# A change to a kernel

A Trainium2 kernel in raw Bass. Each change is traced through the code before it is run; then its result is given, and at the end why.

## The inputs

The reference program's inputs, by name, type and shape:

~~~text
L0_attn_a_x: float32 [32, 256, 128]
L0_attn_a_Wq: float32 [128, 128]
L0_attn_a_Wk: float32 [128, 128]
L0_attn_a_Wv: float32 [128, 128]
L0_attn_a_Wo: float32 [128, 128]
L0_attn_b_W_in: float32 [128, 512]
L0_attn_b_conv_w: float32 [256, 1, 4]
L0_attn_b_conv_b: float32 [256]
L0_attn_b_W_xproj: float32 [256, 32]
L0_attn_b_W_dt: float32 [256, 256]
L0_attn_b_b_dt: float32 [256]
L0_attn_b_A_log: float32 [256, 16]
L0_attn_b_Dp: float32 [256]
L0_attn_b_W_out: float32 [256, 128]
L0_ffn_W_r: float32 [128, 128]
L0_ffn_W_k: float32 [128, 128]
L0_ffn_W_v: float32 [128, 128]
L0_ffn_mu_r: float32 [128]
L0_ffn_mu_k: float32 [128]
~~~

## The kernel

This version passes the check below. Parts that the changes do not touch are left out, as marked.

~~~python
from contextlib import ExitStack
import concourse.bass as bass
from concourse import mybir
P = 128
SEQ = 256
NSEQ = 32
SU = 2
UC = SU * SEQ
TU = UC // P
NU = NSEQ // SU
H, HD = 16, 8
HE = HD + 1
DI = 2
NS = 16
HEAD = 2
TAPS = 4
LN_EPS, ATT_EPS = 1e-5, 1e-12
F32, BF16 = mybir.dt.float32, mybir.dt.bfloat16
ALU = mybir.AluOpType
ACT = mybir.ActivationFunctionType
AX_X = mybir.AxisListType.X
LAYERS = ("att", "ffn1", "mamba", "ffn2")
BROWS = (0, 32, 64)
NB = BROWS[-1] + NS
EXP_LN_SET = 6
def over_units(eng, body):
    body(0, 0, True, False)
    body(1, 1, False, False)
    with eng.Fori(0, (NU - 4) // 2) as i:
        body(i * 2 + 2, 0, False, False)
        body(i * 2 + 3, 1, False, False)
    body(NU - 2, 0, False, False)
    body(NU - 1, 1, False, True)
def is_unit(u):
    return not isinstance(u, int) or u < NU
def after(eng, sem, count):
    if not isinstance(count, int) or count > 0:
        eng.wait_ge(sem, count)
class Weights:
    def __init__(self, nc, ctx, layer, shapes):
        self.tensors = {name: ctx.enter_context(nc.sbuf_tensor(name, shape, F32)) for name, shape in shapes.items()}
        self.loaded = ctx.enter_context(nc.semaphore(f"{layer}_weights_loaded"))
        self.loads = 0
    def __getitem__(self, name):
        return self.tensors[name]
    def load(self, queue, destination, source):
        queue.dma_start(destination, source).then_inc(self.loaded, 16)
        self.loads += 1
    def await_on(self, eng):
        eng.wait_ge(self.loaded, 16 * self.loads)
class Memory:
    def __init__(self, nc, ctx, layer):
        self.nc, self.ctx, self.layer = nc, ctx, layer
    def sb(self, name, shape, dtype=F32):
        return self.ctx.enter_context(self.nc.sbuf_tensor(f"{self.layer}_{name}", shape, dtype))
    def ps(self, name, shape, dtype=F32):
        return self.ctx.enter_context(self.nc.psum_tensor(f"{self.layer}_{name}", shape, dtype))
    def sem(self, name):
        return self.ctx.enter_context(self.nc.semaphore(f"{self.layer}_{name}"))
def unit_cols(x_res, u, c0=0, c1=UC):
    return x_res[:, bass.ds(u, 1), c0:c1].rearrange("p o c -> p (o c)")
class Front:
    def __init__(self, nc, m, x_res, consts):
        self.nc, self.x_res, self.consts = nc, x_res, consts
        self.stats = m.sb("stats", [P, TU, 6])
# ... lines 66 to 70 left out
        self.ps_t = m.ps("ps_t", [P, UC])
# ... lines 72 to 78 left out
    def vector_stats(self, dve, u):
        nc = self.nc
        after(dve, self.mean_ready, u)
        for j in range(TU):
            op = nc.vector.bn_stats(self.stats[:, j, :], unit_cols(self.x_res, u, j * P, (j + 1) * P))
        op.then_inc(self.stats_ready, 1)
        dve.wait_ge(self.stats_ready, u + 1)
        after(dve, self.shift_ready, u)
        nc.vector.memset(self.pad[:], 0.0)
        for j in range(TU):
            op = nc.vector.bn_aggr(self.mean_var[:, j, :], self.stats[:, j, :])
        op.then_inc(self.mean_ready, 1)
    def gpsimd_rstd(self, pool, u):
# ... lines 92 to 95 left out
        nc.gpsimd.tensor_tensor(self.neg_mean[:], self.mean_var[:, :, 0], c["neg_one"][:],
                                ALU.mult).then_inc(self.eps_ready, 1)
        after(pool, self.xn_ready, u)
        pool.wait_ge(self.eps_ready, u + 1)
# ... lines 100 to 102 left out
        nc.gpsimd.tensor_tensor(self.shift[:], self.neg_mean[:], self.rstd[:],
                                ALU.mult).then_inc(self.shift_ready, 1)
    def scalar_normalise(self, act, u):
        nc = self.nc
        act.wait_ge(self.shift_ready, u + 1)
        after(act, self.xn_transposed, u)
        for j in range(TU):
            op = nc.scalar.activation(self.xn[:, j * P:(j + 1) * P],
                                      unit_cols(self.x_res, u, j * P, (j + 1) * P), ACT.Identity,
                                      bias=self.shift[:, j:j + 1], scale=self.rstd[:, j:j + 1])
        op.then_inc(self.xn_ready, 1)
    def tensor_transpose(self, pe, u):
        nc = self.nc
        pe.wait_ge(self.xn_ready, u + 1)
        for j in range(TU):
            op = nc.tensor.transpose(self.ps_t[:, j * P:(j + 1) * P], self.xn[:, j * P:(j + 1) * P],
                                     self.consts["ident"][:])
        op.then_inc(self.xn_transposed, 1)
def seqs(ap):
    return ap.rearrange("p (s t) -> p s t", s=SU)
def ffn_layer(nc, layer, x_res, consts, weights, out_dram):
    wr, wk, wv, mu_r, mu_k = (weights[n] for n in ("wr", "wk", "wv", "mu_r", "mu_k"))
    with ExitStack() as ctx:
        m = Memory(nc, ctx, layer)
        front = Front(nc, m, x_res, consts)
# ... lines 128 to 136 left out
        xt_ready = m.sem("xt_ready")
# ... lines 138 to 146 left out
        x_ready = m.sem("x_ready")
# ... lines 148 to 150 left out
        def _(sp):
            if out_dram is not None:
                with sp.Fori(0, NU) as u:
                    sp.wait_ge(x_ready, u + 1)
                    sp.dma_start(unit_cols(out_dram, u), unit_cols(x_res, u)).then_inc(stored, 16)
                sp.wait_ge(stored, 16 * NU)
        @block.gpsimd
        def _(pool):
            nc.gpsimd.memset(xt[:, :, :, 0:1], 0.0).then_inc(zero_ready, 1)
            pool.wait_ge(zero_ready, 1)
            def difference(u, par):
                pool.wait_ge(xt_ready, u + 1)
                nc.gpsimd.tensor_tensor(seqs(diff[:, par, :]), xt[:, par, :, 1:SEQ + 1], xt[:, par, :, 0:SEQ],
                                        ALU.subtract).then_inc(diff_ready, 1)
            front.gpsimd_rstd(pool, 0)
            difference(0, 0)
            front.gpsimd_rstd(pool, 1)
            def body(u, par, first, last):
                if is_unit(u + 2):
                    front.gpsimd_rstd(pool, u + 2)
                if not last:
                    difference(u + 1, 1 - par)
            over_units(pool, body)
        @block.vector
        def _(dve):
            front.vector_stats(dve, 0)
            weights.await_on(dve)
            def gate(u, par):
                dve.wait_ge(tanh_ready, u + 1)
                dve.wait_ge(v_ready, u + 1)
                after(dve, x_ready, u)
                nc.vector.scalar_tensor_tensor(gated[:], tanh_r[:, par, :], 1.0, ps_v[:], ALU.add,
                                               ALU.mult).then_inc(gated_ready, 1)
                dve.wait_ge(gated_ready, u + 1)
                nc.vector.scalar_tensor_tensor(unit_cols(x_res, u), gated[:], 0.5, unit_cols(x_res, u),
                                               ALU.mult, ALU.add).then_inc(x_ready, 1)
            front.vector_stats(dve, 1)
            def body(u, par, first, last):
                if is_unit(u + 2):
                    front.vector_stats(dve, u + 2)
                dve.wait_ge(diff_ready, u + 1)
                after(dve, rk_ready, u)
                nc.vector.scalar_tensor_tensor(seqs(xr[:]), seqs(diff[:, par, :]), mu_r[:], xt[:, par, :, 0:SEQ],
                                               ALU.mult, ALU.add)
                nc.vector.scalar_tensor_tensor(seqs(xk[:]), seqs(diff[:, par, :]), mu_k[:], xt[:, par, :, 0:SEQ],
                                               ALU.mult, ALU.add).then_inc(mix_ready, 1)
                if not first:
                    gate(u - 1, 1 - par)
            over_units(dve, body)
            gate(NU - 1, 1)
        @block.tensor
        def _(pe):
            front.tensor_transpose(pe, 0)
            weights.await_on(pe)
            def gate(u, par):
                pe.wait_ge(k_act_ready, u + 1)
                for j in range(TU):
                    op = nc.tensor.matmul(ps_v[:, j * P:(j + 1) * P], k_act[:, par, j * P:(j + 1) * P], wv[:],
                                          start=True, stop=True)
                op.then_inc(v_ready, 1)
            def body(u, par, first, last):
                if not last:
                    pe.wait_ge(xt_ready, u + 1)
                    front.tensor_transpose(pe, u + 1)
                if not first:
                    after(pe, gated_ready, u - 1)
                    gate(u - 1, 1 - par)
                after(pe, tanh_ready, u)
                after(pe, relu_ready, u)
                pe.wait_ge(mix_ready, u + 1)
                nc.tensor.matmul(ps_k[:], wk[:], xk[:], start=True, stop=True).then_inc(k_ready, 1)
                for j in range(TU):
                    op = nc.tensor.matmul(ps_r[:, j * P:(j + 1) * P], xr[:, j * P:(j + 1) * P], wr[:],
                                          start=True, stop=True)
                op.then_inc(rk_ready, 1)
            over_units(pe, body)
            pe.wait_ge(gated_ready, NU - 1)
            gate(NU - 1, 1)
        @block.scalar
        def _(act):
            def copy_xt(u, par):
                act.wait_ge(front.xn_transposed, u + 1)
                after(act, mix_ready, u - 1)
                nc.scalar.copy(xt[:, par, :, 1:SEQ + 1], seqs(front.ps_t[:])).then_inc(xt_ready, 1)
            act.wait_ge(zero_ready, 1)
            front.scalar_normalise(act, 0)
            copy_xt(0, 0)
            front.scalar_normalise(act, 1)
            def body(u, par, first, last):
                if not last:
                    copy_xt(u + 1, 1 - par)
                if is_unit(u + 2):
                    front.scalar_normalise(act, u + 2)
                act.wait_ge(k_ready, u + 1)
                nc.scalar.activation(relu_k[:], ps_k[:], ACT.Relu).then_inc(relu_ready, 1)
                act.wait_ge(relu_ready, u + 1)
                after(act, v_ready, u - 1)
                nc.scalar.activation(k_act[:, par, :], relu_k[:], ACT.Square).then_inc(k_act_ready, 1)
                act.wait_ge(rk_ready, u + 1)
                after(act, gated_ready, u - 1)
                nc.scalar.activation(tanh_r[:, par, :], ps_r[:], ACT.Tanh, scale=0.5).then_inc(tanh_ready, 1)
            over_units(act, body)
def attention_layer(nc, layer, x_res, consts, weights, x_head, x_rest):
    TS = SEQ // P
    HB = 4
    NBK = 2
    HS = HB * NBK
    NSL = H // HS
    BC = HB * HD * HE
    D = H * HD
    with ExitStack() as ctx:
        m = Memory(nc, ctx, layer)
        front = Front(nc, m, x_res, consts)
        ps_qkv = m.ps("ps_qkv", [P, TS, 512])
        ps_sum = m.ps("ps_sum", [P, 2, NBK, 512])
        ps_o = m.ps("ps_o", [P, UC])
        w_qkv, w_o = weights["w_qkv"], weights["w_o"]
        triangle, ones = m.sb("triangle", [P, P]), m.sb("ones", [P, P])
        att_eps = m.sb("att_eps", [P, 1])
        xt = m.sb("xt", [P, 2, UC])
        neg_qk, exp_qk = m.sb("neg_qk", [P, TS, 2 * D]), m.sb("exp_qk", [P, TS, 2 * D])
        qk = m.sb("qk", [P, 2, TS, 2 * D])
        v_one = m.sb("v_one", [P, 2, TS, H, HE])
        kv = m.sb("kv", [P, 2, TS, H, HD, HE])
        prod = m.sb("prod", [P, 2, H, HD, HE])
        num_den = m.sb("num_den", [P, TS, H, HE])
        inv_den = m.sb("inv_den", [P, TS, H])
        att = m.sb("att", [P, 2, TU, D])
        att_t = m.sb("att_t", [P, UC])
        constants_ready = m.sem("constants_ready")
        xt_ready = m.sem("xt_ready")
        qkv_ready, neg_ready, v_ready, exp_ready, qk_ready = (
            m.sem(n) for n in ("qkv_ready", "neg_ready", "v_ready", "exp_ready", "qk_ready"))
        kv_ready = m.sem("kv_ready")
        sum_ready, prod_ready = m.sem("sum_ready"), m.sem("prod_ready")
        reduced, inv_ready, att_ready = (
            m.sem(n) for n in ("reduced", "inv_ready", "att_ready"))
        att_transposed, att_t_ready, out_ready, x_ready = (
            m.sem(n) for n in ("att_transposed", "att_t_ready", "out_ready", "x_ready"))
        block = ctx.enter_context(nc.Block())
        @block.gpsimd
        def _(pool):
            nc.gpsimd.memset(att_eps[:], ATT_EPS)
            nc.gpsimd.memset(v_one[:, :, :, :, HD:HE], 1.0)
            nc.gpsimd.memset(ones[:], 1.0)
            nc.gpsimd.memset(triangle[:], 1.0).then_inc(constants_ready, 1)
            pool.wait_ge(constants_ready, 1)
            nc.gpsimd.affine_select(out=triangle[:], in_=triangle[:], compare_op=ALU.is_ge, fill=0.0, base=0,
                                    pattern=[[1, P]], channel_multiplier=-1).then_inc(constants_ready, 1)
            def outer(u, s):
                pool.wait_ge(v_ready, 2 * u + s + 1)
                pool.wait_ge(qk_ready, 2 * u + s + 1)
                for t in range(TS):
                    after(pool, sum_ready, (2 * u + s - 1) * TS * NSL)
                    k = qk[:, s, t, D:2 * D].rearrange("p (h d) -> p h d", h=H).unsqueeze(3)
                    v = v_one[:, s, t].unsqueeze(2)
                    nc.gpsimd.tensor_tensor(kv[:, s, t], k.broadcast_to([P, H, HD, HE]),
                                            v.broadcast_to([P, H, HD, HE]), ALU.mult).then_inc(kv_ready, 1)
            front.gpsimd_rstd(pool, 0)
            front.gpsimd_rstd(pool, 1)
            outer(0, 0)
            def body(u, par, first, last):
                outer(u, 1)
                if is_unit(u + 2):
                    front.gpsimd_rstd(pool, u + 2)
                if not last:
                    outer(u + 1, 0)
            over_units(pool, body)
        @block.vector
        def _(dve):
            def features(u, s):
                q = 2 * u + s
                dve.wait_ge(exp_ready, q + 1)
                after(dve, kv_ready, (q - 1) * TS)
                nc.vector.scalar_tensor_tensor(qk[:, s], ps_qkv[:, :, 0:2 * D], 0.0, exp_qk[:], ALU.max,
                                               ALU.add).then_inc(qk_ready, 1)
            def multiply(u, s, t, n):
                dve.wait_ge(sum_ready, ((2 * u + s) * TS + t) * NSL + n + 1)
                sums = ps_sum[:, n % 2, :, 0:BC].rearrange("p b (x e) -> p b x e", e=HE)
                q = qk[:, s, t, n * HS * HD:(n + 1) * HS * HD].rearrange("p (b x) -> p b x", b=NBK)
                out = prod[:, t, n * HS:(n + 1) * HS].rearrange("p (b h) d e -> p b (h d) e", b=NBK)
                nc.vector.tensor_tensor(out, sums, q.unsqueeze(3).broadcast_to([P, NBK, HB * HD, HE]),
                                        ALU.mult).then_inc(prod_ready, 1)
            def reduce(u, s, t):
                dve.wait_ge(prod_ready, ((2 * u + s) * TS + t + 1) * NSL)
                after(dve, att_ready, 2 * u + s)
                nc.vector.tensor_reduce(num_den[:, t], prod[:, t].rearrange("p h d e -> p h e d"), AX_X,
                                        ALU.add).then_inc(reduced, 1)
            def divide(u, s, par):
                dve.wait_ge(reduced, (2 * u + s + 1) * TS)
                nc.vector.reciprocal(inv_den[:], num_den[:, :, :, HD]).then_inc(inv_ready, 1)
                if s == 0:
                    after(dve, att_transposed, u - 1)
                dve.wait_ge(inv_ready, 2 * u + s + 1)
                out = att[:, par, s * TS:(s + 1) * TS].rearrange("p t (h e) -> p (t h) e", h=H)
                nc.vector.tensor_tensor(out, num_den[:, :, :, 0:HD].rearrange("p t h e -> p (t h) e"),
                                        inv_den[:].rearrange("p t h -> p (t h)").unsqueeze(2)
                                        .broadcast_to([P, TS * H, HD]), ALU.mult).then_inc(att_ready, 1)
            def add_out(u):
                dve.wait_ge(out_ready, u + 1)
                nc.vector.tensor_tensor(unit_cols(x_res, u), ps_o[:], unit_cols(x_res, u),
                                        ALU.add).then_inc(x_ready, 1)
            dve.wait_ge(x_head, 16)
            front.vector_stats(dve, 0)
            front.vector_stats(dve, 1)
            dve.wait_ge(constants_ready, 2)
            features(0, 0)
            multiply(0, 0, 0, 0)
            def body(u, par, first, last):
                for s in range(SU):
                    if s == 1:
                        divide(u, 0, par)
                    elif not first:
                        divide(u - 1, 1, 1 - par)
                    multiply(u, s, 0, 1)
                    if s == 0 and first:
                        dve.wait_ge(x_rest, 16)
                    if s == 0 and is_unit(u + 2):
                        front.vector_stats(dve, u + 2)
                    if s == 1 and not first:
                        add_out(u - 1)
                    if s == 0:
                        features(u, 1)
                    elif not last:
                        features(u + 1, 0)
                    multiply(u, s, 1, 0)
                    reduce(u, s, 0)
                    multiply(u, s, 1, 1)
                    reduce(u, s, 1)
                    if s == 0:
                        multiply(u, 1, 0, 0)
                    elif not last:
                        multiply(u + 1, 0, 0, 0)
            over_units(dve, body)
            divide(NU - 1, 1, 1)
            add_out(NU - 1)
        @block.tensor
        def _(pe):
            def project(u, s, par):
                pe.wait_ge(xt_ready, u + 1)
                after(pe, qk_ready, 2 * u + s)
                for t in range(TS):
                    j = s * TS + t
                    op = nc.tensor.matmul(ps_qkv[:, t, 0:3 * D], xt[:, par, j * P:(j + 1) * P], w_qkv[:],
                                          start=True, stop=True)
                op.then_inc(qkv_ready, 1)
            def sums(u, s, t):
                for n in range(NSL):
                    slot = ((2 * u + s) * TS + t) * NSL + n
                    after(pe, prod_ready, slot - 1)
                    pe.wait_ge(kv_ready, (2 * u + s) * TS + t + 1)
                    for b in range(NBK):
                        h = n * HS + b * HB
                        for tt in range(t + 1):
                            op = nc.tensor.matmul(
                                ps_sum[:, n % 2, b, 0:BC], (triangle if tt == t else ones)[:],
                                kv[:, s, tt, h:h + HB].rearrange("p h d e -> p (h d e)"),
                                start=tt == 0, stop=tt == t)
                    op.then_inc(sum_ready, 1)
            def transpose_att(u, par):
                pe.wait_ge(att_ready, 2 * u + 2)
                after(pe, x_ready, u)
                for j in range(TU):
                    op = nc.tensor.transpose(ps_o[:, j * P:(j + 1) * P], att[:, par, j], consts["ident"][:])
                op.then_inc(att_transposed, 1)
            def project_out(u):
                pe.wait_ge(att_t_ready, u + 1)
                for j in range(TU):
                    op = nc.tensor.matmul(ps_o[:, j * P:(j + 1) * P], att_t[:, j * P:(j + 1) * P], w_o[:],
                                          start=True, stop=True)
                op.then_inc(out_ready, 1)
            front.tensor_transpose(pe, 0)
            weights.await_on(pe)
            pe.wait_ge(constants_ready, 2)
            project(0, 0, 0)
            project(0, 1, 0)
            def body(u, par, first, last):
                sums(u, 0, 0)
                if not last:
                    pe.wait_ge(xt_ready, u + 1)
                    front.tensor_transpose(pe, u + 1)
                if not first:
                    transpose_att(u - 1, 1 - par)
                sums(u, 0, 1)
                if not last:
                    project(u + 1, 0, 1 - par)
                if not first:
                    project_out(u - 1)
                sums(u, 1, 0)
                sums(u, 1, 1)
                if not last:
                    project(u + 1, 1, 1 - par)
            over_units(pe, body)
            transpose_att(NU - 1, 1)
            project_out(NU - 1)
        @block.scalar
        def _(act):
            def copy_xt(u, par):
                act.wait_ge(front.xn_transposed, u + 1)
                after(act, qkv_ready, 2 * u - 2)
                nc.scalar.copy(xt[:, par], front.ps_t[:]).then_inc(xt_ready, 1)
            def take_qkv(u, s):
                q = 2 * u + s
                act.wait_ge(qkv_ready, q + 1)
                after(act, exp_ready, q)
                nc.scalar.activation(neg_qk[:], ps_qkv[:, :, 0:2 * D], ACT.Relu, scale=-1.0).then_inc(neg_ready, 1)
                after(act, kv_ready, (q - 1) * TS)
                nc.scalar.copy(v_one[:, s, :, :, 0:HD],
                               ps_qkv[:, :, 2 * D:3 * D].rearrange("p t (h e) -> p t h e", h=H)).then_inc(v_ready, 1)
                act.wait_ge(neg_ready, q + 1)
                after(act, qk_ready, q)
                nc.scalar.activation(exp_qk[:], neg_qk[:], ACT.Exp, scale=-1.0).then_inc(exp_ready, 1)
            def copy_att(u):
                act.wait_ge(att_transposed, u + 1)
                after(act, out_ready, u)
                nc.scalar.activation(att_t[:], ps_o[:], ACT.Identity, bias=att_eps[:]).then_inc(att_t_ready, 1)
            act.wait_ge(constants_ready, 2)
            front.scalar_normalise(act, 0)
            copy_xt(0, 0)
            front.scalar_normalise(act, 1)
            take_qkv(0, 0)
            take_qkv(0, 1)
            def body(u, par, first, last):
                if not last:
                    copy_xt(u + 1, 1 - par)
                if not first:
                    copy_att(u - 1)
                if not last:
                    take_qkv(u + 1, 0)
                if is_unit(u + 2):
                    front.scalar_normalise(act, u + 2)
                if not last:
                    take_qkv(u + 1, 1)
            over_units(act, body)
            copy_att(NU - 1)
def mamba_layer(nc, layer, x_res, consts, weights):
    NI, NG = 16, 8
    ND, NSC, NBR, NBS = 4, 8, 2, 4
    GS = 2
    LIM_SIG = 2.0 ** 60
    LIM_EXP = 2.0 ** 43
    LN_LIM = 43 * 0.6931471805599453
    with ExitStack() as ctx:
        m = Memory(nc, ctx, layer)
        front = Front(nc, m, x_res, consts)
# ... lines 496 to 526 left out
        decay_ready, driven, scanned, read_out, reduced = (
            m.sem(n) for n in ("decay_ready", "driven", "scanned", "read_out", "reduced"))
# ... lines 529 to 541 left out
        def _(pool):
            nc.gpsimd.memset(xt[:, :, 0:TAPS - 1], 0.0)
            nc.gpsimd.memset(decay[:, :, :, :, 0:1], 0.0).then_inc(zeros_ready, 1)
            pool.wait_ge(zeros_ready, 1)
            front.gpsimd_rstd(pool, 0)
            front.gpsimd_rstd(pool, 1)
            def take_gate(u, par):
                pool.wait_ge(z_sig_ready, u + 1)
                after(pool, y_ready, u - 1)
                nc.gpsimd.tensor_tensor(z_gate[:, par], z_in[:], z_sig[:], ALU.mult).then_inc(gate_ready, 1)
            def gate_y(u, par):
                pool.wait_ge(y_taken, u + 1)
                after(pool, out_ready, u)
                pool.wait_ge(gate_ready, u + 1)
                nc.gpsimd.tensor_tensor(y_gated[:], y_sum[:], z_gate[:, par], ALU.mult).then_inc(y_ready, 1)
            take_gate(0, 0)
            def body(u, par, first, last):
                for k in range(NI):
                    g, slot = k // 2, k % NSC
                    pool.wait_ge(b_all_ready, u * NG + g + 1)
                    pool.wait_ge(scanned, u * NI + k + 1)
                    nc.gpsimd.tensor_tensor(states[:, slot, :, :], states[:, slot, :, :], b_all[:, g % NBS, :, :],
                                            ALU.mult).then_inc(read_out, 1)
                    if k == 1 and is_unit(u + 2):
                        front.gpsimd_rstd(pool, u + 2)
                    if k == 8 and not first:
                        gate_y(u - 1, 1 - par)
                    if k == 14 and not last:
                        take_gate(u + 1, 1 - par)
            over_units(pool, body)
            gate_y(NU - 1, 1)
        @block.vector
        def _(dve):
            front.vector_stats(dve, 0)
            front.vector_stats(dve, 1)
            weights.await_on(dve)
            nc.vector.tensor_scalar(b_dt_lim[:], b_dt[:], LN_LIM, None, ALU.subtract).then_inc(b_lim_ready, 1)
            for t in range(TAPS):
                op = nc.vector.tensor_tensor(w_tap[:, t, :], w_in[:, 0:DI * P], conv_w[:, t, :], ALU.mult)
            op.then_inc(w_tap_ready, 1)
            def limit(buffer, ready, limited, u, bound):
                dve.wait_ge(ready, u + 1)
                nc.vector.tensor_scalar(buffer[:], buffer[:], bound, None, ALU.min).then_inc(limited, 1)
            def take_xc(u, par):
                dve.wait_ge(c_sig_ready, u + 1)
                nc.vector.tensor_tensor(xc[:, par], c_in[:], c_sig[:], ALU.mult).then_inc(xc_ready, 1)
            def take_b_rest(u, par):
                dve.wait_ge(b_hi_ready, u + 1)
                nc.vector.tensor_tensor(b_rest[:], bank_a[0:NB, :], b_parts[:, par, :],
                                        ALU.subtract).then_inc(b_rest_ready, 1)
            def take_b_low(u, par):
                dve.wait_ge(b_mid_ready, u + 1)
                nc.vector.tensor_tensor(b_parts[BROWS[2]:NB, par, :], b_rest[BROWS[2]:NB, :],
                                        b_mid[BROWS[2]:NB, :], ALU.subtract).then_inc(b_parts_ready, 1)
            def take_delta(u, par):
                dve.wait_ge(dt_ln, u + 1)
                nc.vector.tensor_tensor(delta[:, par], dt_exp[:], dt_over[:], ALU.add).then_inc(delta_ready, 1)
                dve.wait_ge(delta_ready, u + 1)
                nc.vector.tensor_tensor(dx[:, par], delta[:, par], xc[:, par], ALU.mult).then_inc(dx_ready, 1)
            def drive(u, par, k):
                g, h, slot = k // 2, k % 2, k % NSC
# ... lines 603 to 606 left out
                nc.vector.tensor_tensor(states[:, slot, :, :],
                                        dx[:, par, h, :].unsqueeze(1).broadcast_to([P, GS, UC]),
                                        ps_br[:, g % NBR, :, :], ALU.mult).then_inc(driven, 1)
            def scan(u, k):
                slot = k % NSC
                dve.wait_ge(decay_ready, u * NI + k + 1)
                dve.wait_ge(driven, u * NI + k + 1)
                flat = states[:, slot, :, :].rearrange("p n c -> p (n c)")
                nc.vector.tensor_tensor_scan(flat, decay[:, k % ND].rearrange("p n s t -> p (n s t)"), flat,
                                             0.0, ALU.mult, ALU.add).then_inc(scanned, 1)
            def take_y(u, par):
                dve.wait_ge(reduced, (u + 1) * NI)
                after(dve, y_ready, u)
                for h in range(DI):
                    op = nc.vector.scalar_tensor_tensor(y_sum[:, h, :], xc[:, par, h, :], d_skip[:, h:h + 1],
                                                        ps_y[:, h, :], ALU.mult, ALU.add)
                op.then_inc(y_taken, 1)
            def add_out(u):
                dve.wait_ge(out_ready, u + 1)
                nc.vector.tensor_tensor(unit_cols(x_res, u), bank_b[:], unit_cols(x_res, u),
                                        ALU.add).then_inc(x_ready, 1)
            limit(c_sig, c_exp, c_lim, 0, LIM_SIG)
            take_xc(0, 0)
# ... lines 630 to 635 left out
            def body(u, par, first, last):
                for k in range(NI):
                    if k == 4 and not first:
                        take_y(u - 1, 1 - par)
                    if k + 1 < NI:
                        drive(u, par, k + 1)
                    elif not last:
                        drive(u + 1, 1 - par, 0)
                    scan(u, k)
                    if k == 0 and is_unit(u + 2):
                        front.vector_stats(dve, u + 2)
                    if k == 3 and not last:
                        limit(c_sig, c_exp, c_lim, u + 1, LIM_SIG)
                    if k == 5 and not last:
                        take_xc(u + 1, 1 - par)
                    if k == 8 and not last:
                        take_b_rest(u + 1, 1 - par)
                    if k == 10 and not last:
                        take_b_low(u + 1, 1 - par)
                    if k == 11 and not last:
                        limit(dt_exp, dt1_taken, dt_lim, u + 1, LIM_EXP)
                    if k == 13 and not first:
                        add_out(u - 1)
                    if k == 13 and not last:
                        take_delta(u + 1, 1 - par)
                    if k == 12 and not last:
                        limit(z_sig, z_exp, z_lim, u + 1, LIM_SIG)
# ... lines 663 to 666 left out
        def _(pe):
            def mm(out, lhsT, rhs, start, stop):
                return nc.tensor.matmul(out, lhsT, rhs, start=start, stop=stop)
            def transpose(u):
                after(pe, dt1_taken, u)
                front.tensor_transpose(pe, u)
            def conv(u, h):
                bank, sem = ((bank_b, c0_ready), (bank_a, c1_ready))[h]
                pe.wait_ge(xt_ready, u + 1)
                if h == 0:
                    after(pe, dt0_taken, u)
# ... lines 678 to 682 left out
            def b_matrix(u, par):
                pe.wait_ge(xc_ready, u + 1)
                pe.wait_ge(z0_copied, u + 1)
                for h in range(DI):
                    op = mm(bank_a[0:NB, :], w_b[:, h, :], xc[:, par, h, :], h == 0, h == DI - 1)
                op.then_inc(bm_ready, 1)
# ... lines 689 to 697 left out
            def z_matrix(u, h):
                bank, sem = ((bank_a, z0_ready), (bank_b, z1_ready))[h]
                pe.wait_ge((c1_copied, c0_copied)[h], u + 1)
                mm(seqs(bank[:]), w_in[:, (DI + h) * P:(DI + h + 1) * P], xt[:, :, TAPS - 1:TAPS - 1 + SEQ],
                   True, True).then_inc(sem, 1)
            def replicate(u, par, g):
                if g == 0:
                    pe.wait_ge(b_parts_ready, u + 1)
                after(pe, driven, (u * NG + g - NBR + 1) * 2)
                after(pe, b_all_ready, u * NG + g - NBR + 1)
                for j in range(GS):
                    op = mm(ps_br[:, g % NBR, j, :], consts["select"][:, g * GS + j, :], b_parts[:, par, :], True, True)
                op.then_inc(br_ready, 1)
            def reduce(u, k):
                g, h, slot = k // 2, k % 2, k % NSC
                if k == 0:
                    after(pe, y_taken, u)
                pe.wait_ge(read_out, u * NI + k + 1)
                for j in range(GS):
                    n = g * GS + j
                    op = mm(ps_y[:, h, :], consts["ident"][:], states[:, slot, j, :], n == 0, n == NS - 1)
                op.then_inc(reduced, 1)
            def project_out(u, last):
                pe.wait_ge(y_ready, u + 1)
                pe.wait_ge(dt0_taken, NU if last else u + 3)
                for j in range(TU):
                    for h in range(DI):
                        op = mm(bank_b[:, j * P:(j + 1) * P], y_gated[:, h, j * P:(j + 1) * P], w_out[:, h, :],
                                h == 0, h == DI - 1)
                op.then_inc(out_ready, 1)
# ... lines 728 to 735 left out
            front.tensor_transpose(pe, 1)
            pe.wait_ge(xt_ready, 2)
            b_matrix(0, 0)
            dt_matrix(0, 0, 0)
# ... lines 740 to 744 left out
            LAG = 4
            def body(u, par, first, last):
                for k in range(NI):
                    if k % 2 == 0:
                        if k < NI - 2:
                            replicate(u, par, k // 2 + 1)
                        elif not last:
                            replicate(u + 1, 1 - par, 0)
                    if k >= LAG:
                        reduce(u, k - LAG)
                    elif not first:
                        reduce(u - 1, NI - LAG + k)
                    if k == 3 and not last:
                        z_matrix(u + 1, 0)
                        z_matrix(u + 1, 1)
                    if k == 6 and not last:
                        b_matrix(u + 1, 1 - par)
                        dt_matrix(u + 1, 1 - par, 0)
                    if k == 8 and not last:
                        dt_matrix(u + 1, 1 - par, 1)
                    if k == 11 and not first:
                        project_out(u - 1, last)
                    if k == 11 and is_unit(u + 2):
                        transpose(u + 2)
                    if k == 14 and is_unit(u + 2):
                        conv(u + 2, 0)
                    if k == 15 and is_unit(u + 2):
                        conv(u + 2, 1)
            over_units(pe, body)
            for k in range(NI - LAG, NI):
                reduce(NU - 1, k)
            pe.wait_ge(x_ready, NU - 1)
            project_out(NU - 1, True)
        @block.scalar
        def _(act):
# ... lines 780 to 788 left out
            def copy_xt(u):
                act.wait_ge(front.xn_transposed, u + 1)
                after(act, z1_ready, u)
                nc.scalar.copy(xt[:, :, TAPS - 1:], seqs(bank_a[:])).then_inc(xt_ready, 1)
            def copy_c(u, h):
                bank, ready, copied = ((bank_b, c0_ready, c0_copied), (bank_a, c1_ready, c1_copied))[h]
                after(act, xc_ready, u)
                act.wait_ge(ready, u + 1)
                nc.scalar.activation(c_in[:, h, :], bank[:], ACT.Identity,
                                     bias=conv_b[:, h:h + 1]).then_inc(copied, 1)
            def exp_c(u):
                act.wait_ge(c0_copied, u + 1)
                act.wait_ge(c1_copied, u + 1)
                nc.scalar.activation(c_sig[:], c_in[:], ACT.Exp, scale=-1.0).then_inc(c_exp, 1)
            def sigmoid_c(u):
                act.wait_ge(c_lim, u + 1)
                nc.scalar.activation(c_sig[:], c_sig[:], ACT.Ln, bias=1.0).then_inc(c_ln, 1)
                act.wait_ge(c_ln, u + 1)
                nc.scalar.activation(c_sig[:], c_sig[:], ACT.Exp, scale=-1.0).then_inc(c_sig_ready, 1)
            def first_b_part(u, par):
                act.wait_ge(bm_ready, u + 1)
                after(act, br_ready, (u - 1) * NG)
                nc.scalar.copy(b_parts[:, par, :], bank_a[0:NB, :]).then_inc(b_hi_ready, 1)
            def second_b_part(u, par):
                act.wait_ge(b_rest_ready, u + 1)
                nc.scalar.copy(b_parts[BROWS[1]:BROWS[2], par, :], b_rest[BROWS[1]:BROWS[2], :])
                nc.scalar.copy(b_mid[BROWS[2]:NB, :], b_rest[BROWS[2]:NB, :]).then_inc(b_mid_ready, 1)
            def take_dt(u, h):
                bank, ready, taken = ((bank_b, dt0_ready, dt0_taken), (bank_a, dt1_ready, dt1_taken))[h]
                act.wait_ge(ready, u + 1)
                after(act, delta_ready, u)
                nc.scalar.activation(dt_exp[:, h, :], bank[:], ACT.Exp, bias=b_dt[:, h:h + 1])
                nc.scalar.activation(dt_over[:, h, :], bank[:], ACT.Relu,
                                     bias=b_dt_lim[:, h:h + 1]).then_inc(taken, 1)
            def ln_dt(u):
                act.wait_ge(dt_lim, u + 1)
                nc.scalar.activation(dt_exp[:], dt_exp[:], ACT.Ln, bias=1.0).then_inc(dt_ln, 1)
            def copy_z(u, h):
                bank, ready, copied = ((bank_a, z0_ready, z0_copied), (bank_b, z1_ready, z1_copied))[h]
                after(act, gate_ready, u)
                act.wait_ge(ready, u + 1)
                nc.scalar.copy(z_in[:, h, :], bank[:]).then_inc(copied, 1)
            def exp_z(u):
                act.wait_ge(z0_copied, u + 1)
                act.wait_ge(z1_copied, u + 1)
                nc.scalar.activation(z_sig[:], z_in[:], ACT.Exp, scale=-1.0).then_inc(z_exp, 1)
            def sigmoid_z(u):
                act.wait_ge(z_lim, u + 1)
                nc.scalar.activation(z_sig[:], z_sig[:], ACT.Ln, bias=1.0).then_inc(z_ln, 1)
                act.wait_ge(z_ln, u + 1)
                nc.scalar.activation(z_sig[:], z_sig[:], ACT.Exp, scale=-1.0).then_inc(z_sig_ready, 1)
# ... lines 840 to 849 left out
            def copy_b(u, g):
                act.wait_ge(br_ready, u * NG + g + 1)
                after(act, read_out, (u * NG + g - NBS + 1) * 2)
                nc.scalar.copy(b_all[:, g % NBS], ps_br[:, g % NBR]).then_inc(b_all_ready, 1)
            AHEAD = 3
            front.scalar_normalise(act, 0)
# ... lines 856 to 875 left out
            def body(u, par, first, last):
                for k in range(NI):
                    if k + AHEAD < NI:
                        exps(u, par, k + AHEAD)
                    elif not last:
                        exps(u + 1, 1 - par, k + AHEAD - NI)
                    if k % 2 == 0:
                        if k < NI - 2:
                            copy_b(u, k // 2 + 1)
                        elif not last:
                            copy_b(u + 1, 0)
                    if k == 6 and is_unit(u + 2):
                        front.scalar_normalise(act, u + 2)
                    if k == 12 and is_unit(u + 2):
                        copy_xt(u + 2)
                    if k == 15 and is_unit(u + 2):
                        copy_c(u + 2, 0)
                    if last:
                        continue
                    if k == 1:
                        copy_c(u + 1, 1)
                    if k == 2:
                        exp_c(u + 1)
                    if k == 4:
                        sigmoid_c(u + 1)
                        copy_z(u + 1, 0)
                        copy_z(u + 1, 1)
                    if k == 7:
                        first_b_part(u + 1, 1 - par)
                    if k == 8:
                        take_dt(u + 1, 0)
                    if k == 9:
                        second_b_part(u + 1, 1 - par)
                        exp_z(u + 1)
                    if k == 10:
                        take_dt(u + 1, 1)
                    if k == 11:
                        ln_dt(u + 1)
                    if k == 12:
                        sigmoid_z(u + 1)
            over_units(act, body)
def start(nc, x_res, consts, att_w, ffn_w, mamba_w, x_head, x_rest, d):
    ident, select, w_b = consts["ident"], consts["select"], mamba_w["w_b"]
    with nc.semaphore("zeroed") as zeroed, nc.semaphore("w_b_zeroed") as w_b_zeroed, nc.Block() as block:
        @block.sync
        def _(sp):
            sp.dma_start(x_res[:, 0:HEAD], d["x"][:, 0:HEAD]).then_inc(x_head, 16)
            att_w.load(sp, att_w["w_qkv"][:], d["W_qkvT"])
            att_w.load(sp, att_w["w_o"][:], d["W_oT"])
            sp.dma_start(x_res[:, HEAD:], d["x"][:, HEAD:]).then_inc(x_rest, 16)
            for name, source in (("wr", "W_rT"), ("wk", "W_kT"), ("wv", "W_vT"), ("mu_r", "mu_r"), ("mu_k", "mu_k")):
                ffn_w.load(sp, ffn_w[name][:], d[source])
            for name, source in (("w_in", "W_in"), ("conv_b", "conv_b"), ("w_dt", "W_dt"), ("b_dt", "b_dt"),
                                 ("a_log", "A_log"), ("d_skip", "Dp"), ("w_out", "W_out")):
                mamba_w.load(sp, mamba_w[name][:], d[source])
            mamba_w.load(sp, mamba_w["conv_w"][:], d["conv_w"].partition_broadcast(P))
            sp.wait_ge(w_b_zeroed, 1)
            for row in BROWS:
                mamba_w.load(sp, w_b[:, :, row:row + NS], d["W_xproj"][:, :, NS:2 * NS])
        @block.gpsimd
        def _(pool):
            nc.gpsimd.memset(w_b[:], 0.0).then_inc(w_b_zeroed, 1)
            for name, value in (("neg_half", -0.5), ("neg_one", -1.0), ("eps", LN_EPS)):
                nc.gpsimd.memset(consts[name][:], value)
            nc.gpsimd.memset(ident[:], 0.0).then_inc(zeroed, 1)
            pool.wait_ge(zeroed, 1)
            nc.gpsimd.affine_select(out=ident[:], in_=ident[:], compare_op=ALU.not_equal, fill=1.0, base=0,
                                    pattern=[[-1, P]], channel_multiplier=1).then_inc(zeroed, 1)
            pool.wait_ge(zeroed, 2)
            nc.gpsimd.memset(select[:], 0.0).then_inc(zeroed, 1)
            pool.wait_ge(zeroed, 3)
            for n, row in enumerate(BROWS):
                nc.gpsimd.affine_select(out=select[:], in_=select[:], compare_op=ALU.not_equal, fill=1.0,
                                        base=-row, pattern=[[-1, NS], [0, P]],
                                        channel_multiplier=1).then_inc(zeroed, 1)
                pool.wait_ge(zeroed, n + 4)
def hybrid_kernel(nc, d):
    with ExitStack() as ctx:
        x_res = ctx.enter_context(nc.sbuf_tensor("x_res", [P, NU, UC], F32))
        consts = {n: ctx.enter_context(nc.sbuf_tensor(n, [P, cols], F32))
                  for n, cols in (("ident", P), ("neg_half", TU), ("neg_one", TU), ("eps", TU))}
        consts["select"] = ctx.enter_context(nc.sbuf_tensor("select", [NB, NS, P], BF16))
# ... lines 958 to 962 left out
        x_head, x_rest = (ctx.enter_context(nc.semaphore(n)) for n in ("x_head", "x_rest"))
# ... lines 964 to 969 left out
                def _(dve):
                    dve.wait_ge(x_head, 16)
                    dve.wait_ge(x_rest, 16)
# ... lines 973 to 977 left out
def kernel(**inputs):
# ... lines 979 to 981 left out
    def a(name):
        return np.asarray(inputs[name])
    def halves(w):
        return w.reshape(DI, P, -1).transpose(1, 0, 2)
# ... lines 986 to 1003 left out
    for name, array in arrays.items():
        array = np.ascontiguousarray(array)
        feed[f"in_{name}"] = array
        dram[name] = nc.dram_tensor(f"in_{name}", array.shape, mybir.dt.from_np(array.dtype),
                                    kind="ExternalInput").ap()
    dram["out"] = nc.dram_tensor("out_x", (P, NU, UC), F32, kind="ExternalOutput").ap()
# ... lines 1010 to 1013 left out
~~~

## The check

Each version is built for the chip and then run in the instruction-level simulator with its race detector on. The run must end, and the outputs must be finite and agree with the reference within bounds. A version can fail by a data race, a semaphore race, a deadlock, NaN or inf, wrong values, a read of memory that it has not written, or a refusal by the build. The simulator fills memory that was never written with NaN and refuses most reads of bytes that still belong to an earlier tile.

## Change 1, to the kernel above

~~~diff
--- before.py
+++ after.py
@@ -263,9 +263,12 @@
         front = Front(nc, m, x_res, consts)
         ps_qkv = m.ps("ps_qkv", [P, TS, 512])
         ps_sum = m.ps("ps_sum", [P, 2, NBK, 512])
-        ps_o = m.ps("ps_o", [P, UC])
+        ps_o = front.ps_t
+        ps_carry = m.ps("ps_carry", [P, 512])
+        KV, QT, CARRY = slice(0, H * HE), slice(H * HE, H * HE + P), slice(H * HE + P, 2 * H * HE + P)
         w_qkv, w_o = weights["w_qkv"], weights["w_o"]
-        triangle, ones = m.sb("triangle", [P, P]), m.sb("ones", [P, P])
+        triangle = m.sb("triangle", [P, P])
+        same_head = m.sb("same_head", [P, H, HE])
         att_eps = m.sb("att_eps", [P, 1])
         xt = m.sb("xt", [P, 2, UC])
         neg_qk, exp_qk = m.sb("neg_qk", [P, TS, 2 * D]), m.sb("exp_qk", [P, TS, 2 * D])
@@ -273,6 +276,8 @@
         v_one = m.sb("v_one", [P, 2, TS, H, HE])
         kv = m.sb("kv", [P, 2, TS, H, HD, HE])
         prod = m.sb("prod", [P, 2, H, HD, HE])
+        state = m.sb("state", [P, H * HE])
+        q_t = m.sb("q_t", [P, P])
         num_den = m.sb("num_den", [P, TS, H, HE])
         inv_den = m.sb("inv_den", [P, TS, H])
         att = m.sb("att", [P, 2, TU, D])
@@ -283,8 +288,11 @@
             m.sem(n) for n in ("qkv_ready", "neg_ready", "v_ready", "exp_ready", "qk_ready"))
         kv_ready = m.sem("kv_ready")
         sum_ready, prod_ready = m.sem("sum_ready"), m.sem("prod_ready")
-        reduced, inv_ready, att_ready = (
-            m.sem(n) for n in ("reduced", "inv_ready", "att_ready"))
+        kv_total_ready, state_ready, q_transposed, q_t_ready, carry_ready, carried = (
+            m.sem(n) for n in ("kv_total_ready", "state_ready", "q_transposed", "q_t_ready", "carry_ready",
+                               "carried"))
+        reduced = m.sem("reduced")
+        inv_ready, att_ready = m.sem("inv_ready"), m.sem("att_ready")
         att_transposed, att_t_ready, out_ready, x_ready = (
             m.sem(n) for n in ("att_transposed", "att_t_ready", "out_ready", "x_ready"))
         block = ctx.enter_context(nc.Block())
@@ -292,11 +300,17 @@
         def _(pool):
             nc.gpsimd.memset(att_eps[:], ATT_EPS)
             nc.gpsimd.memset(v_one[:, :, :, :, HD:HE], 1.0)
-            nc.gpsimd.memset(ones[:], 1.0)
+            nc.gpsimd.memset(same_head[:], 1.0)
             nc.gpsimd.memset(triangle[:], 1.0).then_inc(constants_ready, 1)
             pool.wait_ge(constants_ready, 1)
             nc.gpsimd.affine_select(out=triangle[:], in_=triangle[:], compare_op=ALU.is_ge, fill=0.0, base=0,
-                                    pattern=[[1, P]], channel_multiplier=-1).then_inc(constants_ready, 1)
+                                    pattern=[[1, P]], channel_multiplier=-1)
+            nc.gpsimd.affine_select(out=same_head[:], in_=same_head[:], compare_op=ALU.is_ge, fill=0.0, base=0,
+                                    pattern=[[-HD, H], [0, HE]], channel_multiplier=1).then_inc(constants_ready, 1)
+            pool.wait_ge(constants_ready, 2)
+            nc.gpsimd.affine_select(out=same_head[:], in_=same_head[:], compare_op=ALU.is_ge, fill=0.0,
+                                    base=HD - 1, pattern=[[HD, H], [0, HE]],
+                                    channel_multiplier=-1).then_inc(constants_ready, 1)
             def outer(u, s):
                 pool.wait_ge(v_ready, 2 * u + s + 1)
                 pool.wait_ge(qk_ready, 2 * u + s + 1)
@@ -336,8 +350,18 @@
                 after(dve, att_ready, 2 * u + s)
                 nc.vector.tensor_reduce(num_den[:, t], prod[:, t].rearrange("p h d e -> p h e d"), AX_X,
                                         ALU.add).then_inc(reduced, 1)
+            def keep_heads(u, s):
+                dve.wait_ge(kv_total_ready, 2 * u + s + 1)
+                dve.wait_ge(q_t_ready, 2 * u + s + 1)
+                after(dve, carry_ready, 2 * u + s)
+                nc.vector.tensor_tensor(state[:], ps_carry[:, KV], same_head[:].rearrange("p h e -> p (h e)"),
+                                        ALU.mult).then_inc(state_ready, 1)
             def divide(u, s, par):
                 dve.wait_ge(reduced, (2 * u + s + 1) * TS)
+                dve.wait_ge(carry_ready, 2 * u + s + 1)
+                second = num_den[:, 1].rearrange("p h e -> p (h e)")
+                nc.vector.tensor_tensor(second, ps_carry[:, CARRY], second, ALU.add).then_inc(carried, 1)
+                dve.wait_ge(carried, 2 * u + s + 1)
                 nc.vector.reciprocal(inv_den[:], num_den[:, :, :, HD]).then_inc(inv_ready, 1)
                 if s == 0:
                     after(dve, att_transposed, u - 1)
@@ -353,7 +377,7 @@
             dve.wait_ge(x_head, 16)
             front.vector_stats(dve, 0)
             front.vector_stats(dve, 1)
-            dve.wait_ge(constants_ready, 2)
+            dve.wait_ge(constants_ready, 3)
             features(0, 0)
             multiply(0, 0, 0, 0)
             def body(u, par, first, last):
@@ -373,6 +397,7 @@
                         features(u, 1)
                     elif not last:
                         features(u + 1, 0)
+                    keep_heads(u, s)
                     multiply(u, s, 1, 0)
                     reduce(u, s, 0)
                     multiply(u, s, 1, 1)
@@ -394,22 +419,34 @@
                     op = nc.tensor.matmul(ps_qkv[:, t, 0:3 * D], xt[:, par, j * P:(j + 1) * P], w_qkv[:],
                                           start=True, stop=True)
                 op.then_inc(qkv_ready, 1)
-            def sums(u, s, t):
-                for n in range(NSL):
+            def sums(u, s, t, slots=range(NSL)):
+                for n in slots:
                     slot = ((2 * u + s) * TS + t) * NSL + n
                     after(pe, prod_ready, slot - 1)
                     pe.wait_ge(kv_ready, (2 * u + s) * TS + t + 1)
                     for b in range(NBK):
                         h = n * HS + b * HB
-                        for tt in range(t + 1):
-                            op = nc.tensor.matmul(
-                                ps_sum[:, n % 2, b, 0:BC], (triangle if tt == t else ones)[:],
-                                kv[:, s, tt, h:h + HB].rearrange("p h d e -> p (h d e)"),
-                                start=tt == 0, stop=tt == t)
+                        op = nc.tensor.matmul(ps_sum[:, n % 2, b, 0:BC], triangle[:],
+                                              kv[:, s, t, h:h + HB].rearrange("p h d e -> p (h d e)"),
+                                              start=True, stop=True)
                     op.then_inc(sum_ready, 1)
-            def transpose_att(u, par):
+            def total(u, s):
+                q = 2 * u + s
+                after(pe, state_ready, q)
+                nc.tensor.matmul(ps_carry[:, KV], qk[:, s, 0, D:2 * D],
+                                 v_one[:, s, 0].rearrange("p h e -> p (h e)"),
+                                 start=True, stop=True).then_inc(kv_total_ready, 1)
+                after(pe, q_t_ready, q)
+                nc.tensor.transpose(ps_carry[:, QT], qk[:, s, 1, 0:D], consts["ident"][:]).then_inc(q_transposed, 1)
+            def carry(u, s):
+                pe.wait_ge(q_t_ready, 2 * u + s + 1)
+                pe.wait_ge(state_ready, 2 * u + s + 1)
+                after(pe, carried, 2 * u + s)
+                nc.tensor.matmul(ps_carry[:, CARRY], q_t[:], state[:], start=True, stop=True).then_inc(carry_ready, 1)
+            def transpose_att(u, par, last):
                 pe.wait_ge(att_ready, 2 * u + 2)
                 after(pe, x_ready, u)
+                pe.wait_ge(xt_ready, NU if last else u + 3)
                 for j in range(TU):
                     op = nc.tensor.transpose(ps_o[:, j * P:(j + 1) * P], att[:, par, j], consts["ident"][:])
                 op.then_inc(att_transposed, 1)
@@ -421,27 +458,33 @@
                 op.then_inc(out_ready, 1)
             front.tensor_transpose(pe, 0)
             weights.await_on(pe)
-            pe.wait_ge(constants_ready, 2)
+            pe.wait_ge(constants_ready, 3)
             project(0, 0, 0)
             project(0, 1, 0)
             def body(u, par, first, last):
                 sums(u, 0, 0)
+                total(u, 0)
                 if not last:
-                    pe.wait_ge(xt_ready, u + 1)
+                    after(pe, x_ready, u - 1)
                     front.tensor_transpose(pe, u + 1)
+                sums(u, 0, 1, (0,))
+                carry(u, 0)
                 if not first:
-                    transpose_att(u - 1, 1 - par)
-                sums(u, 0, 1)
+                    transpose_att(u - 1, 1 - par, last)
+                sums(u, 0, 1, (1,))
                 if not last:
                     project(u + 1, 0, 1 - par)
+                sums(u, 1, 0)
+                total(u, 1)
                 if not first:
                     project_out(u - 1)
-                sums(u, 1, 0)
-                sums(u, 1, 1)
+                sums(u, 1, 1, (0,))
+                carry(u, 1)
+                sums(u, 1, 1, (1,))
                 if not last:
                     project(u + 1, 1, 1 - par)
             over_units(pe, body)
-            transpose_att(NU - 1, 1)
+            transpose_att(NU - 1, 1, True)
             project_out(NU - 1)
         @block.scalar
         def _(act):
@@ -460,23 +503,29 @@
                 act.wait_ge(neg_ready, q + 1)
                 after(act, qk_ready, q)
                 nc.scalar.activation(exp_qk[:], neg_qk[:], ACT.Exp, scale=-1.0).then_inc(exp_ready, 1)
+            def copy_q(u, s):
+                act.wait_ge(q_transposed, 2 * u + s + 1)
+                after(act, carried, 2 * u + s)
+                nc.scalar.copy(q_t[:], ps_carry[:, QT]).then_inc(q_t_ready, 1)
             def copy_att(u):
                 act.wait_ge(att_transposed, u + 1)
                 after(act, out_ready, u)
                 nc.scalar.activation(att_t[:], ps_o[:], ACT.Identity, bias=att_eps[:]).then_inc(att_t_ready, 1)
-            act.wait_ge(constants_ready, 2)
+            act.wait_ge(constants_ready, 3)
             front.scalar_normalise(act, 0)
             copy_xt(0, 0)
             front.scalar_normalise(act, 1)
             take_qkv(0, 0)
             take_qkv(0, 1)
             def body(u, par, first, last):
+                copy_q(u, 0)
                 if not last:
                     copy_xt(u + 1, 1 - par)
                 if not first:
                     copy_att(u - 1)
                 if not last:
                     take_qkv(u + 1, 0)
+                copy_q(u, 1)
                 if is_unit(u + 2):
                     front.scalar_normalise(act, u + 2)
                 if not last:
~~~

### Trace

1. Diff in order.
- `ps_o` becomes `front.ps_t`. `ps_carry` [P,512] is new, with KV = 0:144, QT = 144:272, CARRY = 272:416. `ones` is dropped; `same_head` [P,16,9] is added.
- `state` [P,144] and `q_t` [P,128] are added in SBUF.
- Six semaphores are added.
- GpSimd: `same_head` gets a memset and two `affine_select`; `constants_ready` now reaches 3.
- DVE: `keep_heads` is new, and `divide` adds CARRY to `num_den[:, 1]`. The constants wait becomes 3.
- `keep_heads(u, s)` is placed before `multiply(u, s, 1, 0)`.
- PE: `sums` takes slots and uses only the triangle. `total` and `carry` are new, and `transpose_att` gains an `xt_ready` wait.
- PE body: reordered, and the wait before `front.tensor_transpose` changes.
- ACT: `copy_q` is new and is called twice per body.

2. Space. PSUM holds ps_t 1 bank, ps_qkv 2, ps_sum 4 and ps_carry 1, which is 8. CARRY ends at byte 1664 of 2048. SBUF grows by 576+576+512-512 = 1152 bytes per partition, which is small.

3. Mask and algebra. The first select keeps p-8h >= 0 and the second keeps 7+8h-p >= 0, so row (h,d) keeps only head h. `total` gives K^T·[V,1] for the first 128 tokens, and `q_t` rows are (h,d). `q_t.T @ state` is then the part that `ones` used to add for t=1. The second select waits for `constants_ready` 2, attached to the first select of `same_head`. The triangle select precedes it on the same queue, and consumers wait for 3. Values agree.

4. Operand legality. `keep_heads` and the new add in `divide` each read one PSUM input and one SBUF input on VectorE and write fp32 to SBUF. The matmuls read SBUF and write within one bank. Three regions share that bank and each is a single start=True group. The Trainium skill's PSUM page says start clears bits and not data, so the other regions keep their values.

5. Sharing `ps_t`. Does `tensor_transpose(u+1)` overwrite unread data after `pe.wait_ge(xt_ready, u + 1)` is gone? For u=0, `project(0,0,0)` already waited for xt_ready 1. For u=1, `project(1,0)` in body 0 waited for 2. For u=5, `project(5,0)` in body 4 waited for 6. The earlier attention use is `project_out(u-2)`, read by `add_out(u-2)`, which brings x_ready to u-1, exactly the new wait. `transpose_att(u-1)` waits for xt_ready u+2, so `copy_xt(u+1)` is done. In the last body the wait is 16, and 16 copies exist. This sharing is ordered.

6. `v_one` and `qk` now have a PE reader. `total(u,0)` follows `sums(u,0,0)`, whose kv_ready wait carries v_ready and qk_ready through GpSimd. The overwrite by `take_qkv(u+1,0)` waits for qkv_ready 2u+3, raised by `project(u+1,0)`, later on PE than `total(u,0)`; matmuls complete in order. `features(u+1,0)` comes after exp_ready from that same call. The s=1 case is the same through `project(u+1,1)`.

7. `state`, `q_t` and `num_den`. `keep_heads` q waits for carry_ready q, so the old state has been read. `copy_q` q waits for carried q, later than the carry matmul that read q_t. The add into `second` waits for both reductions and the reciprocal waits for carried; the next reduction waits for att_ready. No byte overlap is left open here.

8. Deadlock. PE body u runs slots 8u and 8u+1, total(u,0), transpose, slot 8u+2, carry(u,0). That carry needs `keep_heads(u,0)`, which needs multiply 8u+1, features(u,1) and copy_q(u,0). ACT starts the body with that copy, whose carried 2u comes from `divide(u-1,1)`, earlier on DVE. `transpose_att` needs `copy_xt(u+1)`, ahead of `copy_att` on ACT. `add_out(u-1)` on DVE needs `project_out(u-1)`, now after slots 8u+4 and 8u+5 and total(u,1). Those need prod_ready 8u+4 and state_ready 2u+1, both raised before `add_out`. In the last body the skipped calls are matched on all engines. No cycle appears.

9. Bank sharing in `ps_carry`. PE writes KV, QT and CARRY; DVE reads KV and CARRY; ACT reads QT. The skill's PSUM page states that two engines touching one bank and quadrant at once collide even at disjoint columns. Pairs within one q, and last one with q-1:
- KV/QT write against the `keep_heads` read: `keep_heads` waits for kv_total_ready and q_t_ready. Ordered.
- `copy_q` read against the `carry` write: `pe.wait_ge(q_t_ready, 2 * u + s + 1)`. Ordered.
- `keep_heads` read against the `carry` write: the state_ready wait. Ordered.
- `copy_q` q against the `divide` q-1 read: `after(act, carried, 2 * u + s)`. Ordered.

10. Remaining pair: does anything order `total` q after the read of CARRY in `divide` q-1? `total` has `after(pe, state_ready, q)` and `after(pe, q_t_ready, q)`. Take u=0, s=1, q=1. state_ready 1 is `keep_heads(0,0)`, before `divide(0,0)` on DVE. q_t_ready 1 came before that. Preceding `sums(0,1,0)` waits: slot 4 needs prod_ready 3, slot 5 needs prod_ready 4, and kv_ready needs 3. prod_ready 4 is `multiply(0,0,1,1)`. After it DVE still has `reduce(0,0,1)`, `multiply(0,1,0,0)` and `divide(0,0)`. kv_ready comes from GpSimd, which waits for v_ready, qk_ready and sum_ready, none of them behind that divide.

11. The same pair at s=0, u=5: `total(5,0)` follows slot 41, which waits for prod_ready 40, `multiply(4,1,1,1)`. `divide(4,1)` comes after that and after `multiply(5,0,0,0)`. The waits that would cover it, among them `after(pe, carried, ...)` in `carry` and `att_ready` in `transpose_att`, come later on PE. Reverse order is not enforced either: `divide` waits for carry_ready q, not for kv_total_ready q+1. PE writes columns 0:144, then 144:272, of the bank DVE reads at 272:416 on all partitions, unordered.

12. Weighing. Build, mask, values, shared `ps_t` and wait chains close. The open pair is met first at `total(0,1)` against `divide(0,0)` and recurs for every later q. Disjoint columns keep values right if the accesses miss each other, so a detector that looked only at bytes or actual timing might let it through. The forecast is a PSUM bank conflict between TensorE and VectorE in `ps_carry`.

Verdict before the run: it fails with a data race (chance of passing: 20 in 100).

### Result

The version failed with a data race.

~~~text
PsumBankConflict: PSUM bank conflict (core 0): DVE READ(att_ps_carry) and the earlier PE WRITE(att_ps_carry) both use PSUM bank 7, partitions 0-31, and nothing orders them: the earlier instruction is PE instruction #31 and engine DVE is only synchronized with PE instructions through #27.
Prior Instruction I-971 :  PE Matmult wait:S[att_q_t_ready]>=1 out=[dt.float32@att_ps_carry_set+144:[[512, 128], [1, 128]]] in=[dt.float32@ident_set:[[128, 128], [1, 128]], dt.float32@att_qk_set+768:[[1024, 128], [1, 128]]] start_tensor_calc=True stop_tensor_calc=True is_transpose=True tile_size=(128, 128) tile_position=(0, 0)  update:S[att_q_transposed]++1
Current Instruction I-359 : DVE TensorTensor wait:S[att_carry_ready]>=1 out=[dt.float32@att_num_den_set+144:[[288, 128], [1, 144]]] in=[dt.float32@att_ps_carry_set+272:[[512, 128], [1, 144]], dt.float32@att_num_den_set+144:[[288, 128], [1, 144]]] op=AluOpType.add  update:S[att_carried]++1
~~~

## Trying a fix

Step 10 found this fault. PE #31, the transpose awaiting att_q_t_ready 1, belongs to total(0,1); the DVE add awaiting att_carry_ready 1 is divide(0,0), synchronized with PE only through #27. Before its first write, total q needs carried to reach q.

~~~diff
--- before.py
+++ after.py
@@ -434,4 +434,5 @@
                 q = 2 * u + s
                 after(pe, state_ready, q)
+                after(pe, carried, q)
                 nc.tensor.matmul(ps_carry[:, KV], qk[:, s, 0, D:2 * D],
                                  v_one[:, s, 0].rearrange("p h e -> p (h e)"),
~~~

Both writes in total q now follow the CARRY read of divide q-1, in either half of a unit. The new risk is a wait cycle. Before that add, DVE needs slot 4q for its last multiply and carry q-1; PE issues both before total q, and the att_transposed wait comes after the add. The remaining ps_carry pairs are already ordered, so only an overlooked second fault weighs against a pass. Chance of passing: 90 in 100.

The patched version passed the check.

The pass confirms that with `after(pe, carried, q)` in `total` no conflict is reported and no wait cycle appears; the patched version was not run on a chip. The patch cures the fault and keeps the change. It gives up the overlap of `total` q with `divide` q-1 up to its add. The wait on `carried` in `carry` is implied; those on `state_ready` and `q_t_ready` in `total` are too, since `carry` q-1 waits for the same counts earlier on PE.

## Why change 1 failed

The deciding rule is in the Trainium skill's PSUM page: order engines by bank and quadrant, even at disjoint columns. Before the change, the `ones` matmuls added this term in `ps_sum`. There `after(pe, prod_ready, slot - 1)` held PE until DVE had read the slot's two banks.

On a chip (not run), overlapping accesses would raise `PSUM_COLLISION`, and the skill page reports mostly wrong data for colliding reads, so this is real harm.

The trace in hindsight. The forecast was right. Step 10 decided it: it asked what orders `total` q after the CARRY read of `divide` q-1, and found that none of the waits ahead of `total` does. Step 11's numbers recount correctly: slot 41 needs `prod_ready` 40, raised by slot 39, `multiply(4,1,1,1)`.

Step 12 left open whether a detector looking only at bytes would pass the kernel. The result shows that this check is not such a detector, since it reports bank and partitions across disjoint columns. The pass of the patched version agrees with the closures of shared `ps_t` in step 5 and of the wait chains in step 8.

To carry over. When several regions with different producers and readers are packed into one PSUM bank, check each engine's accesses against every other engine's accesses to any region in the same quadrants, reads against reads included and across iterations too, and see that a wait orders each pair. Here the wait on the last reader had to stand before the first write of the next round.
